# A change to a kernel

A Trainium2 kernel in raw Bass for eight cores. Each change is traced through the code before it is run; then its result is given, and at the end why.

## The inputs

The reference program's inputs, by name, type and shape, before any split over the cores:

~~~text
L0_attn_a_x: float32 [8, 2048, 1024]
L0_attn_a_Wq: float32 [1024, 1024]
L0_attn_a_Wk: float32 [1024, 1024]
L0_attn_a_Wv: float32 [1024, 1024]
L0_attn_b_norm1_w: float32 [1024]
L0_attn_b_Wq: float32 [1024, 1024]
L0_attn_b_Wk: float32 [1024, 1024]
L0_attn_b_Wv: float32 [1024, 1024]
L0_attn_b_beta_w: float32 [1024, 1]
L0_attn_b_beta_b: float32 [1]
L0_attn_b_Wo: float32 [1024, 1024]
L0_attn_b_alpha_logit: float32 [1024]
L0_attn_b_norm2_w: float32 [1024]
L0_attn_b_w_gate: float32 [1024, 2048]
L0_attn_b_w_up: float32 [1024, 2048]
L0_attn_b_w_down: float32 [2048, 1024]
L0_ffn_w_router: float32 [1024]
L0_ffn_W1: float32 [1024, 4096]
L0_ffn_b1: float32 [4096]
L0_ffn_W2: float32 [4096, 1024]
L0_ffn_b2: float32 [1024]
~~~

## The kernel

This version passes the check below. Parts that the changes do not touch are left out, as marked.

~~~python
import numpy as np
import ml_dtypes
from contextlib import ExitStack
import concourse.bass as bass
import concourse.mybir as mybir
from concourse.bass_utils import run_bass_kernel_spmd
F32 = mybir.dt.float32
BF16 = mybir.dt.bfloat16
I32 = mybir.dt.int32
AF = mybir.ActivationFunctionType
ALU = mybir.AluOpType
AX = mybir.AxisListType.X
BF = ml_dtypes.bfloat16
P = 128
B = 8
T = 2048
D = 1024
# ... lines 18 to 21 left out
NT = T // P
ND = D // P
# ... lines 24 to 37 left out
    ii = np.arange(P)[None, :]
# ... lines 39 to 58 left out
SIGNALS = [
# ... lines 60 to 69 left out
    [('a_wvdiag', 1), ('ab_asig', 1), ('ab_m_htr', 16)],
    [('a_wvmm', 1), ('ab_hem', 16), ('ab_m_hev', 16)],
    [('a_ld0', 128), ('ab_htr', 16), ('ab_m_rstd', 4)],
    [('a_ld1', 128), ('ab_hev', 16), ('ab_m_ms', 5)],
# ... lines 74 to 81 stand in the diff
    [('a_ownev', 16), ('ab_ssv', 1)],
    [('a_qmm', 16), ('ab_P0', 4)],
# ... lines 84 to 112 left out
    [('ab_uev0', 16)],
    [('ab_uev1', 16)],
# ... lines 115 to 131 stand in the diff
    [('ab_pk2', 64)],
    [('ab_pk3', 64)],
# ... lines 134 to 175 left out
    [('ab_xst1', 16)],
    [('ab_xst2', 16)],
# ... lines 178 to 184 stand in the diff
    [('ld_fb1', 16)],
    [('ab_m_pow', 1)],
]
class Mem:
# ... lines 189 to 191 left out
    def sb(self, name, shape, dtype):
        return self.es.enter_context(self.nc.sbuf_tensor(name, list(shape), dtype))
    def ps(self, name, shape, dtype=F32):
        return self.es.enter_context(self.nc.psum_tensor(name, list(shape), dtype))
def build_nc():
# ... lines 197 to 199 left out
    wD = {}
    for nm, shape in [('aWq', [D, D]), ('aWk', [D, D]), ('aWv', [D, D]), ('f_router', [1, D]), ('fW1', [D, FF]), ('fb1', [P, FF // P]), ('fW2', [FF, D]), ('fb2', [1, D]), ('b_n1', [P, D // P]), ('bWq', [D, D]), ('bWk', [D, D]), ('bWv', [D, D]), ('b_betaw', [P, D // P]), ('b_betab', [1, 1]), ('bWo', [D, D]), ('b_alpha', [P, D // P]), ('b_n2', [P, D // P]), ('b_gate', [D, HID]), ('b_up', [D, HID]), ('b_down', [HID, D])]:
        wD[nm] = nc.dram_tensor(nm, shape, F32, kind='ExternalInput').ap()
    cD = {}
    for nm, arr in consts.items():
        dt = BF16 if arr.dtype == BF else F32
        cD[nm] = nc.dram_tensor('c_' + nm, list(arr.shape), dt, kind='ExternalInput').ap()
# ... lines 207 to 216 left out
def emit(b, consts, cD, wD, x_all, out, sel_dram, upd_dram, y_dram):
# ... lines 218 to 226 left out
    def sem(name):
        return handles[name]
    def at(name, count):
        return bases[name] + count
    def total(name):
        return totals[name]
# ... lines 233 to 235 left out
    x_tok = b.sb('x_tok', (P, NT * D), F32)
    cS = {}
    for nm, arr in consts.items():
        dt = BF16 if arr.dtype == BF else F32
        cS[nm] = b.sb('cs_' + nm, arr.shape, dt)
    st = {nm: b.sb('st_' + nm, (P, NT), F32) for nm in ['rstd', 'nmr', 'rstd1']}
    ag2 = b.sb('st_ag2', (P, 2 * NT), F32)
    yag = b.sb('yst_ag', (P, 256), F32)
# ... lines 244 to 262 left out
    bn12 = mv[:, 0:12 * NT]
    ab_v8, ab_rec8, ab_sq8 = (dotw[:, k * 2 * NT:(k + 1) * 2 * NT] for k in range(3))
    m_rec, m_score, m_dot, m_a1, m_a2, m_red, m_nb, m_cum = (coef[:, k * NT:(k + 1) * NT] for k in range(8))
# ... lines 266 to 285 stand in the diff
        at_.update(onehot=at_['sdg'], rowv=at_['sdg'] + 4, prm=at_['sdg'] + 5)
    MOD_SHAPE.update(onehot=((P, NT * P), BF16), rowv=((P, 16 * NT), BF16), prm=((P, 18 * NT), F32))
    mod_buf = [{nm: at_kib(f'm{inv}_{nm}', MOD_SHAPE[nm][0], MOD_SHAPE[nm][1], kib) for nm, kib in MOD_AT[inv].items()} for inv in range(2)]
    def stage_psum(name):
        es_ps = ExitStack()
# ... lines 291 to 294 left out
    def fill_rows(g, inv):
        rows = mod_buf[inv]['xn'].bitcast(F32)[:, :].rearrange('p (tt e) -> p tt e', tt=NT)
        g.memset(rows[:, :, D // 2 + 1:SELW // 2], 0.0).then_inc(sem(f'v{inv}_xpad'), 1)
# ... lines 298 to 305 left out
        ii = v.scalar_tensor_tensor(out=dot_scrs[inv][i % 2], in0=x_tok[:, tt * D:(tt + 1) * D], scalar=1.0, in1=r_bcs[inv][:, :],
                                    op0=ALU.mult, op1=ALU.mult, accum_out=m_dot[:, tt:tt + 1])
# ... lines 308 to 310 left out
    def emit_attn_a():
# ... lines 312 to 329 left out
        es_ps = ExitStack()
# ... lines 331 to 335 left out
        es_ps = ExitStack()
# ... lines 337 to 720 left out
    ab_eb = bstat[:, 16:24]
    ab_asig = bstat[:, 24:32]
# ... lines 723 to 725 left out
    ab_bb = bstat[:, 96:97]
# ... lines 727 to 729 left out
    btw16 = bt16[:, :]
    ab_nb = yag[:, 32:48]
    ab_s1 = yag[:, 48:64]
    ab_e1 = yag[:, 64:80]
    n1w = yag[:, 0:8]
    n2w = yag[:, 8:16]
    alph = yag[:, 16:24]
# ... lines 737 to 769 stand in the diff
        L = mod_buf[inv]
        xn, acc, sel_fm, sel_tok, h1q, w1, w2 = (L[k] for k in ('xn', 'acc', 'sel_fm', 'sel_tok', 'h1q', 'w1', 'w2'))
        sdg, cmp_ = L['sdg'], L['cmp']
        b2_bc = b2_bcs[inv]
# ... lines 774 to 779 stand in the diff
        meta_w = xn32[:, :].rearrange('p (tt e) -> p tt e', tt=NT)[:, :, 512]
        sel32 = sel_tok.bitcast(F32)
# ... lines 782 to 786 left out
        es_ps = ExitStack()
# ... lines 788 to 792 left out
        es_ps = ExitStack()
# ... lines 794 to 797 left out
        def mod_gpsimd(g):
# ... lines 799 to 801 left out
            for c in range(8):
                g.indirect_dma_start(out=sel32[:, c * SELW // 2:(c + 1) * SELW // 2], out_offset=None, in_=selv,
                                     in_offset=bass.IndirectOffsetOnAxis(idx_sel[:, c:c + 1], axis=0), bounds_check=bc2_reg,
                                     oob_is_err=True).then_inc(sem(V + f'gat{c}'), 16)
            if inv == 0:
                g.dma_start(out=w2[:, :].rearrange('p (k n) -> p k n', k=ND),
                            in_=wD['fW2'].rearrange('(k p) n -> p k n', p=P)[:, 0:ND, :]).then_inc(sem(V + 'ldw2'), 16)
            for q in range(1, NQ4):
# ... lines 810 to 818 stand in the diff
                    g.dma_start(out=n2w, in_=wD['b_n2']).then_inc(sem('ab_vecs'), 16)
                    g.dma_start(out=alph, in_=wD['b_alpha']).then_inc(sem('ab_vecs'), 16)
                    g.dma_start(out=btw, in_=wD['b_betaw']).then_inc(sem('ab_vecs'), 16)
                    g.dma_start(out=swv_tmp[0:1, 0:1], in_=wD['b_betab']).then_inc(sem('ab_vecs'), 16)
                if inv == 0 and q == 2:
                    g.wait_ge(sem(V + 'h2ev'), at(V + 'h2ev', 16))
                    g.dma_start(out=bwv[:, :].rearrange('p (k n) -> p k n', k=ND), in_=wD['bWv'].rearrange('(k p) n -> p k n', p=P)).then_inc(sem('ab_wv_ld'), 16)
            if inv == 0:
                g.wait_ge(sem('zrow'), at('zrow', 16))
                g.wait_ge(sem(V + 'gidx'), at(V + 'gidx', 1))
                for tt in range(NT):
                    if tt < 8:
                        g.wait_ge(sem(V + f'upd{tt % 2}'), at(V + f'upd{tt % 2}', 16 * (tt // 2 + 1)))
                        g.wait_ge(sem(V + 'xln'), at(V + 'xln', tt + 1))
                    if tt == 8:
# ... lines 834 to 840 stand in the diff
                    g.wait_ge(sem(V + 'h2ev'), at(V + 'h2ev', 48 + 2 * rt + 2))
                    g.indirect_dma_start(out=out, out_offset=bass.IndirectOffsetOnAxis(idx_sel[:, rt:rt + 1], axis=0),
                                         in_=acc[:, rt * D:(rt + 1) * D], in_offset=None, bounds_check=bc2_reg, oob_is_err=True,
                                         compute_op=ALU.add).then_inc(sem(V + 'sadd'), 16)
                g.wait_ge(sem(V + 'sadd'), at(V + 'sadd', 128))
        @blk.sync
        def mod_sync(s):
            s.wait_ge(sem(V + 'xpad'), at(V + 'xpad', 1))
            for tt in range(NT):
                s.wait_ge(sem(V + 'xn'), at(V + 'xn', tt + 1))
                s.dma_start(out=selv[tt * P:(tt + 1) * P, :],
# ... lines 852 to 858 stand in the diff
            else:
                dv = out.rearrange('(tt p) d -> p tt d', p=P)
                xv = x_tok[:, :].rearrange('p (tt d) -> p tt d', tt=NT)
# ... lines 862 to 867 left out
        def mod_vector(v):
# ... lines 869 to 875 left out
            v.reciprocal(out=m_rec[:, :], in_=m_rec[:, :]).then_inc(sem(V + 'inv'), 1)
# ... lines 877 to 898 left out
                ii.then_inc(sem(V + 'cmp'), 1)
            def rank_finish():
# ... lines 901 to 909 left out
                v.tensor_tensor_scan(out=m_cum[:, 1:NT], data0=cS['ones32'][:, 0:NT - 1], data1=m_flag[:, 0:NT - 1],
                                     initial=0.0, op0=ALU.mult, op1=ALU.add).then_inc(sem(V + 'flag'), 1)
# ... lines 912 to 953 left out
                v.wait_ge(sem(V + f'gat{c}'), at(V + f'gat{c}', 16))
            v.tensor_copy(w_sel[:, :], sel_w).then_inc(sem(V + 'meta'), 1)
# ... lines 956 to 962 stand in the diff
                    v.drain()
                if q == 0:
                    v.tensor_tensor(out=a_, in0=h2ps[m % 4][:, :], in1=b2_bc[:, h * 512:(h + 1) * 512],
                                    op=ALU.add).then_inc(sem(V + 'h2ev'), 1)
                else:
                    if q == 1 and h == 0:
# ... lines 969 to 976 stand in the diff
            s.wait_ge(sem(V + 'inv'), at(V + 'inv', 1))
            s.activation(out=st['rstd'][:, :], in_=m_rec[:, :], func=AF.Sqrt).then_inc(sem(V + 'rstd'), 1)
            s.wait_ge(sem(V + 'score'), at(V + 'score', 1))
            s.activation(out=meta_w, in_=m_score[:, :], func=AF.Sigmoid)
            s.wait_ge(sem(V + 'nmr'), at(V + 'nmr', 1))
            for tt in range(NT):
                s.activation(out=xn[:, tt * SELW:tt * SELW + D], in_=x_tok[:, tt * D:(tt + 1) * D], func=AF.Identity,
                             scale=st['rstd'][:, tt:tt + 1], bias=st['nmr'][:, tt:tt + 1]).then_inc(sem(V + 'xn'), 1)
# ... lines 985 to 988 left out
            for q, u, ft, r0, w in ((q, u, *unit) for q in range(NQ4) for u, unit in enumerate(ups[q])):
# ... lines 990 to 994 left out
                             bias=fb1_s[:, q * 8 + ft:q * 8 + ft + 1]).then_inc(sem(V + 'gelu'), 1)
                if q == 1 and u >= 8:
                    rt = u - 8
                    s.wait_ge(sem(V + 'h2ev'), at(V + 'h2ev', 2 * rt + 2))
# ... lines 999 to 1001 left out
        def mod_tensor(t):
# ... lines 1003 to 1015 left out
                t.wait_ge(sem(V + 'cmp'), at(V + 'cmp', NT - J))
# ... lines 1017 to 1022 left out
            t.matmul(pos[:, 0:NT], lhsT=cS['ones32'][:, :], rhs=m_cum[:, :], start=False, stop=True).then_inc(sem(V + 'pos'), 1)
# ... lines 1024 to 1029 left out
            def sel_transpose(c):
# ... lines 1031 to 1033 left out
                for dt in range(ND):
                    ii = t.transpose(out=selps[c % 2][:, dt * P:(dt + 1) * P], in_=sel_tok[:, c * SELW + dt * P:c * SELW + (dt + 1) * P],
                                     identity=cS['ident16'][:, :])
# ... lines 1037 to 1045 stand in the diff
                    if n >= 4:
                        t.wait_ge(sem(V + 'gelu'), at(V + 'gelu', n - 3))
                    for dt in range(ND):
                        ii = t.matmul(h1ps[n % 4][:, 0:w], lhsT=w1[:, dt * D + ft * P:dt * D + (ft + 1) * P],
                                      rhs=sel_fm[:, dt * D + r0:dt * D + r0 + w], start=dt == 0, stop=dt == ND - 1)
# ... lines 1051 to 1068 stand in the diff
    es_mtr.enter_context(nc.psum_tensor('ab_mpad', [P, T], F32))
    mtr = [es_mtr.enter_context(nc.psum_tensor(f'ab_mtr{i}', [P, D], BF16)) for i in range(2)]
    es_mtr.close()
    def m_group_sums(v, lo, hi):
        v.drain()
        for tt in range(lo, hi):
# ... lines 1075 to 1081 left out
        v.reciprocal(out=ab_ms[:, lo:hi], in_=ab_ms[:, lo:hi]).then_inc(sem('ab_m_ms'), 1)
# ... lines 1083 to 1091 left out
    def m_transpose(t, tt):
# ... lines 1093 to 1095 left out
        for dt in range(ND):
            ii = t.transpose(out=mtr[tt % 2][:, dt * P:(dt + 1) * P], in_=m_rot[tt % 2][:, dt * P:(dt + 1) * P],
                             identity=cS['ident16'][:, :])
        ii.then_inc(sem('ab_m_htr'), 1)
    def m_evict(v, tt):
        v.wait_ge(sem('ab_m_htr'), at('ab_m_htr', tt + 1))
        sb, tl = divmod(tt, 4)
        v.tensor_tensor(out=xfm16[:, sb * 4096:(sb + 1) * 4096].rearrange('p (dt t) -> p dt t', dt=ND)[:, :, tl * P:(tl + 1) * P],
                        in0=mtr[tt % 2][:, :].rearrange('p (dt t) -> p dt t', dt=ND),
                        in1=n2w.unsqueeze(2).to_broadcast([P, ND, P]), op=ALU.mult).then_inc(sem('ab_m_hev'), 1)
    def emit_attnb():
        V = 'ab_'
        NSB = 4
        SROWS = NT // 2
# ... lines 1110 to 1120 stand in the diff
        bwq = xt16[:, 8192:16384]
# ... lines 1122 to 1133 stand in the diff
        es_ps = ExitStack()
        bank0h = es_ps.enter_context(nc.psum_tensor('ab_bank0h', [P, 512], BF16))
        es_ps.close()
        dgram = bank[0:4]
        pj = bank[4:8]
# ... lines 1139 to 1143 left out
        def fm_sb(buf, sb, dt, lo=0, hi=512):
            return buf[:, sb * 4096 + dt * 512 + lo:sb * 4096 + dt * 512 + hi]
# ... lines 1146 to 1190 left out
        def attn_b_gpsimd(g):
            g.wait_ge(sem(V + 'hem'), at(V + 'hem', 4))
            g.wait_ge(sem(V + 'xst0'), at(V + 'xst0', 16))
            g.dma_start(out=bwo.rearrange('p (k n) -> p k n', k=ND), in_=wD['bWo'].rearrange('(k p) n -> p k n', p=P)).then_inc(sem(V + 'wo_ld'), 16)
            g.wait_ge(sem(V + 'hem'), at(V + 'hem', 8))
            g.wait_ge(sem(V + 'xst1'), at(V + 'xst1', 16))
            g.dma_start(out=bwq.rearrange('p (k n) -> p k n', k=ND), in_=wD['bWq'].rearrange('(k p) n -> p k n', p=P)).then_inc(sem(V + 'wq_ld'), 16)
        @blk.sync
# ... lines 1199 to 1206 stand in the diff
                s.wait_ge(sem(V + f'xst{j}'), at(V + f'xst{j}', 16))
            for i in range(NT):
# ... lines 1209 to 1213 left out
                if i >= 4:
                    s.wait_ge(sem(V + 'xl'), at(V + 'xl', i - 3))
# ... lines 1216 to 1266 stand in the diff
                                     scalar2=None, op0=ALU.mult)
            ii.then_inc(sem(V + 'wos'), 1)
# ... lines 1269 to 1281 left out
            v.wait_ge(sem(V + 'beta'), at(V + 'beta', 1))
# ... lines 1283 to 1297 left out
                                    in1=cS['ident16'][:, :].unsqueeze(1).to_broadcast([P, 4, P]), op=ALU.add).then_inc(sem(V + 'invTe'), 1)
# ... lines 1299 to 1332 left out
            def o_add(i):
                v.wait_ge(sem(V + 'xl'), at(V + 'xl', i + 1))
                v.wait_ge(sem(V + 'omm'), at(V + 'omm', i + 1))
                for h in range(2):
                    lo = i * D + h * 512
# ... lines 1338 to 1346 left out
            for i in range(NT):
# ... lines 1348 to 1369 left out
                for tt in M_TILES.get(i, ((), ()))[1]:
                    m_evict(v, tt)
            o_add(NT - 1)
            x_stats(NT - 1)
# ... lines 1374 to 1381 stand in the diff
                             scale=asc[:, tt:tt + 1], bias=bsc[:, tt:tt + 1]).then_inc(sem(V + 'hem'), 1)
            def k_evict(n):
# ... lines 1384 to 1409 stand in the diff
            for n in range(64):
                s.wait_ge(sem(V + 'pmm'), at(V + 'pmm', n + 1))
# ... lines 1412 to 1419 left out
            def g_evict(I, j):
                lo = (max(-1, j - 4 * I) + 1) * P
                n = tile_no('g', I, j)
                s.wait_ge(sem(V + 'tmm0'), at(V + 'tmm0', n + 1))
                s.activation(out=g_tile(I, j)[:, lo:512], in_=bankG[:, lo:512], func=AF.Identity).then_inc(sem(V + 'tev0'), 1)
# ... lines 1425 to 1433 left out
            for i in range(NT):
# ... lines 1435 to 1447 left out
                s.activation(out=u_tok[:, i * D + 512:(i + 1) * D], in_=w_ps(i, 1)[:, :], func=AF.Identity).then_inc(sem(V + 'uev1'), 1)
                s.wait_ge(sem(V + f'xrl{i % 4}'), at(V + f'xrl{i % 4}', 16 * (i // 4 + 1)))
                s.activation(out=x_tok[:, i * D:(i + 1) * D], in_=x_tok[:, i * D:(i + 1) * D], func=AF.Identity, scale=ab_s1[:, i:i + 1],
                             bias=ab_nb[:, i:i + 1]).then_inc(sem(V + 'xl'), 1)
# ... lines 1452 to 1457 left out
                        s_evict(I, j)
                for tt in M_TILES.get(i + 1, ((), ()))[0]:
# ... lines 1460 to 1485 stand in the diff
                    for dt in range(ND):
                        t.matmul(bank[2][:, tt:tt + 1], lhsT=fm_tile(h_fm, tt, dt), rhs=btw16[:, dt:dt + 1], start=dt == 0, stop=dt == ND - 1)
                if g == 3:
                    t.wait_ge(sem(V + 'vecs'), at(V + 'vecs', 80))
                    ii = t.matmul(bank[2][:, NT:NT + 1], lhsT=cS['ones32'][0:1, :], rhs=swv_tmp[0:1, 0:1], start=True, stop=True)
# ... lines 1491 to 1512 stand in the diff
                    for dt in range(ND):
                        ii = t.matmul(dgram[g][:, q * P:(q + 1) * P], lhsT=fm_tile(k_fm, k, dt), rhs=fm_tile(k_fm, k, dt),
                                      start=dt == 0, stop=dt == ND - 1)
# ... lines 1516 to 1521 stand in the diff
                    tt, h = divmod(n, 2)
                    for dt in range(ND):
                        ii = t.matmul(pj[n % 4][:, :], lhsT=v_fm[:, dt * T + tt * P:dt * T + (tt + 1) * P],
# ... lines 1525 to 1565 left out
            def kq_tile(kind, I, j):
# ... lines 1567 to 1569 left out
                lo = (jj + 1) * P if kind == 'g' else max(0, jj) * P
# ... lines 1571 to 1580 left out
                    ii = t.transpose(out=mtr[0][:, dt * P:(dt + 1) * P], in_=fm_tile(k_fm, j, dt), identity=cS['ident16'][:, :])
# ... lines 1582 to 1681 left out
    def emit_mlp():
        V = 'ab_'
# ... lines 1684 to 1705 left out
                        v.wait_ge(sem(V + 'm_umm'), at(V + 'm_umm', fi + 1))
# ... lines 1707 to 1709 left out
                        ii.then_inc(sem(V + 'm_pev'), 1)
# ... lines 1711 to 1715 left out
                            v.wait_ge(sem(V + 'm_dmm'), at(V + 'm_dmm', 8 * gidx + 2 * ttl + nh + 1))
# ... lines 1717 to 1731 left out
        def mlp_scalar(s):
# ... lines 1733 to 1746 left out
            s.wait_ge(sem(V + 'm_pev'), at(V + 'm_pev', total(V + 'm_pev')))
            for tt in range(NT - 4, NT - 1):
                xt, mean, var = x_tok[:, tt * D:(tt + 1) * D], ag2[:, 2 * tt:2 * tt + 1], ag2[:, 2 * tt + 1:2 * tt + 2]
# ... lines 1750 to 1779 left out
                            t.wait_ge(sem(V + 'm_pev'), at(V + 'm_pev', fi - 1))
                        for dt in range(ND):
                            ii = t.matmul(psA[2 + ft % 2][:, 0:512], lhsT=wu_buf[:, dt * D + ft * P:dt * D + (ft + 1) * P], rhs=xfm16[:, tb * 4096 + dt * 512:tb * 4096 + (dt + 1) * 512], start=dt == 0, stop=dt == ND - 1)
                        ii.then_inc(sem(V + 'm_umm'), 1)
# ... lines 1784 to 1795 left out
                                    t.wait_ge(sem(V + 'm_pev'), at(V + 'm_pev', gidx * ND + ff + 1))
                                ii = t.matmul(dst, lhsT=prod_t[:, ff * 512 + ttl * P:ff * 512 + (ttl + 1) * P], rhs=wd_buf[:, ff * D + nh * 512:ff * D + (nh + 1) * 512], start=ff == 0, stop=ff == ND - 1)
                            ii.then_inc(sem(V + 'm_dmm'), 1)
        @blk.gpsimd
        def mlp_gpsimd(g):
# ... lines 1801 to 1816 left out
            g.dma_start(out=mod_buf[1]['w1'][:, :].rearrange('p (k n) -> p k n', k=ND),
                        in_=wD['fW1'].rearrange('(k p) n -> p k n', p=P)[:, :, 0:D]).then_inc(sem('v1_ldw1'), 16)
            g.dma_start(out=mod_buf[1]['w2'][:, :].rearrange('p (k n) -> p k n', k=ND),
                        in_=wD['fW2'].rearrange('(k p) n -> p k n', p=P)[:, 0:ND, :]).then_inc(sem('v1_ldw2'), 16)
            for tt in range(NT):
                if tt == NT - 4:
                    g.wait_ge(sem(V + 'm_gmm'), at(V + 'm_gmm', 8 * NTB))
                    load_gate(1)
                    g.wait_ge(sem(V + 'm_umm'), at(V + 'm_umm', 8 * NTB))
                    load_up(1)
                if tt == NT - 1:
                    g.wait_ge(sem(V + 'm_dmm'), at(V + 'm_dmm', 8 * NTB))
                    load_down(1)
                g.wait_ge(sem(V + 'm_xadd'), at(V + 'm_xadd', 2 * (tt + 1)))
                if tt >= 4:
# ... lines 1832 to 1840 stand in the diff
    emit_mod(1)
_CACHE = {}
# ... lines 1843 to 1859 left out
~~~

## The check

Each version is built for the chip and then run in the instruction-level simulator with its race detector on. The run must end, and the outputs must be finite and agree with the reference within bounds. A version can fail by a data race, a semaphore race, a deadlock, NaN or inf, wrong values, a read of memory that it has not written, or a refusal by the build. The simulator fills memory that was never written with NaN and refuses most reads of bytes that still belong to an earlier tile.

## Change 1, to the kernel above

~~~diff
--- before.py
+++ after.py
@@ -74,8 +74,9 @@
     [('a_ld2', 128), ('ab_bmm', 1), ('ab_m_gmm', 64)],
     [('a_ld3', 128), ('ab_bbv', 1), ('ab_m_umm', 64)],
     [('a_ld4', 128), ('ab_beta', 1), ('ab_m_pev', 64)],
-    [('a_ld5', 128), ('ab_vmm', 8)],
-    [('a_ld6', 128), ('ab_vscan', 8)],
+    [('a_ld5', 128), ('ab_vmm', 32)],
+    [('a_ld6', 128), ('ab_vscan', 32)],
+    [('ab_vcast', 32)],
     [('a_ld7', 128), ('ab_kmm', 32)],
     [('a_ownln', 16), ('ab_kev', 32)],
     [('a_owntr', 16), ('ab_dgmm', 4)],
@@ -115,17 +116,22 @@
     [('ab_omm', 16)],
     [('ab_oev', 16)],
     [('ab_xl', 16)],
-    [('ab_xin0', 32)],
-    [('ab_xin1', 32)],
-    [('ab_xin2', 32)],
-    [('ab_xin3', 32)],
+    [('ab_xt0', 16)],
+    [('ab_xt1', 16)],
+    [('ab_xt2', 16)],
+    [('ab_xt3', 16)],
+    [('ab_xt4', 16)],
+    [('ab_xt5', 16)],
+    [('ab_xt6', 16)],
+    [('ab_xt7', 16)],
     [('ab_xin4', 32)],
     [('ab_xin5', 32)],
     [('ab_xin6', 32)],
     [('ab_xin7', 32)],
-    [('ab_rec', 4)],
-    [('ab_sq', 4)],
-    [('ab_asc', 4)],
+    [('ab_rec', 5)],
+    [('ab_sq', 5)],
+    [('ab_asc', 5)],
+    [('ab_btw', 1)],
     [('ab_wd1', 16)],
     [('ab_pk0', 64)],
     [('ab_pk1', 64)],
@@ -178,7 +184,7 @@
     [('ab_xst3', 16)],
     [('zrow', 16)],
     [('v0_ldw1', 64), ('v1_ldw1', 64)],
-    [('v0_ldw2', 64), ('v1_ldw2', 64)],
+    [('v0_ldw2', 80), ('v1_ldw2', 64)],
     [('v0_ldr', 16), ('v1_ldr', 16)],
     [('v0_ldb2', 16), ('v1_ldb2', 16)],
     [('ld_c', 240)],
@@ -266,20 +272,21 @@
     arena = (nc.sbuf_base + 31) // 32 * 32
     def at_kib(name, shape, dtype, kib):
         return nc.alloc_sbuf_tensor_at(name, list(shape), dtype, offset=arena + int(kib * 1024))
-    xfm16 = at_kib('xln_fm', (P, ND * T), BF16, 34)
-    wg_buf = at_kib('wg_buf', (P, ND * D), BF16, 66)
-    xb16 = at_kib('gate_prod', (P, 8192), BF16, 82)
+    xfm16 = at_kib('xln_fm', (P, ND * T), BF16, 66)
+    wg_buf = at_kib('wg_buf', (P, ND * D), BF16, 34)
+    xb16 = at_kib('gate_prod', (P, 8192), BF16, 50)
+    h_fm = at_kib('h_fm', (P, ND * T), BF16, 34)
     wu_buf = at_kib('wu_buf', (P, ND * D), BF16, 98)
     wd_buf = at_kib('wd_buf', (P, ND * D), BF16, 0)
     dot_scr = at_kib('dot_scr', (P, 2 * D), BF16, 116)
     m_rot = [at_kib('m_rot0', (P, D), BF16, 32), at_kib('m_rot1', (P, D), BF16, 134.25)]
     dot_scrs = [[dot_scr[:, 0:D], dot_scr[:, D:2 * D]], [m_rot[0][:, :], m_rot[1][:, :]]]
     r_bcs = [at_kib('r_bc', (P, D), F32, 120), at_kib('r_bc1', (P, D), F32, 130.25)]
-    b2_bcs = [at_kib('b2_bc', (P, D), F32, 124), at_kib('b2_bc1', (P, D), F32, 84)]
+    b2_bcs = [at_kib('b2_bc', (P, D), F32, 124), at_kib('b2_bc1', (P, D), F32, 52)]
     bwk = at_kib('bwk', (P, ND * D), BF16, 100)
     bwv = at_kib('bwv', (P, ND * D), BF16, 116)
     MOD_AT = [dict(xn=0, acc=0, sel_fm=34, w1=50, sel_tok=100, h1q=66, w2=84, sdg=100, cmp=108),
-              dict(xn=34, acc=34, sel_fm=0, w1=16, sel_tok=97.5, h1q=66.25, w2=114, sdg=98, cmp=106)]
+              dict(xn=65, acc=65, sel_fm=0, w1=16, sel_tok=97.5, h1q=34, w2=114, sdg=98, cmp=106)]
     MOD_SHAPE = dict(xn=((P, NT * SELW), BF16), acc=((P, 8 * D), F32), sel_fm=((P, ND * D), BF16), w1=((P, ND * D), BF16),
                      sel_tok=((P, 8 * SELW), BF16), h1q=((P, 8 * D), BF16), w2=((P, ND * D), BF16), sdg=((P, T), F32), cmp=((P, 2 * T), BF16))
     for at_ in MOD_AT:
@@ -737,33 +744,57 @@
     btw = yag[:, 24:32]
     asc = yag[:, 80:96]
     bsc = yag[:, 96:112]
-    def norm_stats(v, j):
-        v.wait_ge(sem(f'ab_xin{j}'), at(f'ab_xin{j}', 32))
-        for tt in (2 * j, 2 * j + 1):
-            v.bn_stats(bn12[:, 12 * tt:12 * tt + 6], x_tok[:, tt * D:tt * D + 512])
-            v.bn_stats(bn12[:, 12 * tt + 6:12 * tt + 12], x_tok[:, tt * D + 512:(tt + 1) * D])
+    NORM_GROUPS = [(0, 4), (4, 6), (6, 8), (8, 12), (12, 16)]
+    def xin(tt):
+        return f'ab_xt{tt}' if tt < 8 else f'ab_xin{tt // 2}'
+    def norm_stats(v, tt):
+        v.wait_ge(sem(xin(tt)), at(xin(tt), total(xin(tt))))
+        v.bn_stats(bn12[:, 12 * tt:12 * tt + 6], x_tok[:, tt * D:tt * D + 512])
+        v.bn_stats(bn12[:, 12 * tt + 6:12 * tt + 12], x_tok[:, tt * D + 512:(tt + 1) * D])
     def norm_group_roots(v, g):
+        lo, hi = NORM_GROUPS[g]
+        n = hi - lo
         v.drain()
-        for tt in range(4 * g, 4 * g + 4):
+        for tt in range(lo, hi):
             v.bn_aggr(ag2[:, 2 * tt:2 * tt + 2], bn12[:, 12 * tt:12 * tt + 12])
         v.drain()
-        var4 = ag2[:, 8 * g + 1:8 * g + 8:2]
-        v.tensor_scalar(out=ab_v8[:, 8 * g:8 * g + 4], in0=var4, scalar1=1e-05, scalar2=None, op0=ALU.add)
-        v.tensor_scalar(out=ab_v8[:, 8 * g + 4:8 * g + 8], in0=var4, scalar1=1.0 + 1e-06, scalar2=1e-11, op0=ALU.mult, op1=ALU.add)
+        var = ag2[:, 2 * lo + 1:2 * hi:2]
+        v.tensor_scalar(out=ab_v8[:, 2 * lo:2 * lo + n], in0=var, scalar1=1e-05, scalar2=None, op0=ALU.add)
+        v.tensor_scalar(out=ab_v8[:, 2 * lo + n:2 * hi], in0=var, scalar1=1.0 + 1e-06, scalar2=1e-11, op0=ALU.mult, op1=ALU.add)
         v.drain()
-        v.reciprocal(out=ab_rec8[:, 8 * g:8 * g + 8], in_=ab_v8[:, 8 * g:8 * g + 8]).then_inc(sem('ab_rec'), 1)
+        v.reciprocal(out=ab_rec8[:, 2 * lo:2 * hi], in_=ab_v8[:, 2 * lo:2 * hi]).then_inc(sem('ab_rec'), 1)
     def norm_sqrt(s, g):
+        lo, hi = NORM_GROUPS[g]
         s.wait_ge(sem('ab_rec'), at('ab_rec', g + 1))
-        s.activation(out=ab_sq8[:, 8 * g:8 * g + 8], in_=ab_rec8[:, 8 * g:8 * g + 8], func=AF.Sqrt).then_inc(sem('ab_sq'), 1)
+        s.activation(out=ab_sq8[:, 2 * lo:2 * hi], in_=ab_rec8[:, 2 * lo:2 * hi], func=AF.Sqrt).then_inc(sem('ab_sq'), 1)
     def norm_scales(v, g):
+        lo, hi = NORM_GROUPS[g]
+        n = hi - lo
         v.wait_ge(sem('ab_sq'), at('ab_sq', g + 1))
-        mean4 = ag2[:, 8 * g:8 * g + 8:2]
-        v.tensor_copy(ab_s1[:, 4 * g:4 * g + 4], ab_sq8[:, 8 * g:8 * g + 4])
-        v.scalar_tensor_tensor(out=ab_nb[:, 4 * g:4 * g + 4], in0=mean4, scalar=-1.0, in1=ab_sq8[:, 8 * g:8 * g + 4],
+        mean = ag2[:, 2 * lo:2 * hi:2]
+        v.tensor_copy(asc[:, lo:hi], ab_sq8[:, 2 * lo + n:2 * hi])
+        v.scalar_tensor_tensor(out=bsc[:, lo:hi], in0=mean, scalar=-1.0, in1=ab_sq8[:, 2 * lo + n:2 * hi],
+                               op0=ALU.mult, op1=ALU.mult).then_inc(sem('ab_asc'), 1)
+        v.tensor_copy(ab_s1[:, lo:hi], ab_sq8[:, 2 * lo:2 * lo + n])
+        v.scalar_tensor_tensor(out=ab_nb[:, lo:hi], in0=mean, scalar=-1.0, in1=ab_sq8[:, 2 * lo:2 * lo + n],
                                op0=ALU.mult, op1=ALU.mult)
-        v.tensor_copy(asc[:, 4 * g:4 * g + 4], ab_sq8[:, 8 * g + 4:8 * g + 8])
-        v.scalar_tensor_tensor(out=bsc[:, 4 * g:4 * g + 4], in0=mean4, scalar=-1.0, in1=ab_sq8[:, 8 * g + 4:8 * g + 8],
-                               op0=ALU.mult, op1=ALU.mult).then_inc(sem('ab_asc'), 1)
+    es_htr = ExitStack()
+    htr = [es_htr.enter_context(nc.psum_tensor(f'ab_ht{i}', [P, D], BF16)) for i in range(2)]
+    es_htr.close()
+    def h_transpose(t, tt):
+        t.wait_ge(sem('ab_hem'), at('ab_hem', tt + 1))
+        if tt >= 2:
+            t.wait_ge(sem('ab_hev'), at('ab_hev', tt - 1))
+        for dt in range(ND):
+            ii = t.transpose(out=htr[tt % 2][:, dt * P:(dt + 1) * P], in_=m_rot[tt % 2][:, dt * P:(dt + 1) * P],
+                             identity=cS['ident16'][:, :])
+        ii.then_inc(sem('ab_htr'), 1)
+    def h_evict(v, tt):
+        v.wait_ge(sem('ab_htr'), at('ab_htr', tt + 1))
+        sb, tl = divmod(tt, 4)
+        v.tensor_tensor(out=h_fm[:, sb * 4096:(sb + 1) * 4096].rearrange('p (dt t) -> p dt t', dt=ND)[:, :, tl * P:(tl + 1) * P],
+                        in0=htr[tt % 2][:, :].rearrange('p (dt t) -> p dt t', dt=ND),
+                        in1=n1w.unsqueeze(2).to_broadcast([P, ND, P]), op=ALU.mult).then_inc(sem('ab_hev'), 1)
     def emit_mod(inv):
         V = f'v{inv}_'
         NQ4 = FF // D
@@ -774,6 +805,11 @@
         ups = [[(ft, a * 256, 256) for a in range(2) for ft in range(8)] + [(ft, 512, 512) for ft in range(8)]]
         ups += [[(ft, h * 512, 512) for h in range(2) for ft in range(8)] for q in range(1, NQ4)]
         up0 = [0, 24, 40, 56]
+        downs = [[(rt, h) for rt in range(8) for h in range(2)] for q in range(NQ4)]
+        if inv == 0:
+            downs[2] = [(rt, h) for h in range(2) for rt in range(8)]
+            downs[3] = [(rt, h) for h in range(2) for rt in range(4)] + [(rt, h) for rt in range(4, 8) for h in range(2)]
+        row_done = [48 + max(u for u, (rt, h) in enumerate(downs[3]) if rt == r) + 1 for r in range(8)]
         mean_f = -32.0 if inv == 0 else -1.0
         selv = sel_dram.ap()
         xn32 = xn.bitcast(F32)
@@ -810,9 +846,15 @@
                 g.wait_ge(sem(V + 'h1mm'), at(V + 'h1mm', up0[q]))
                 g.dma_start(out=w1[:, :].rearrange('p (k n) -> p k n', k=ND),
                             in_=wD['fW1'].rearrange('(k p) n -> p k n', p=P)[:, :, q * D:(q + 1) * D]).then_inc(sem(V + 'ldw1'), 16)
-                g.wait_ge(sem(V + 'h2mm'), at(V + 'h2mm', 16 * q))
-                g.dma_start(out=w2[:, :].rearrange('p (k n) -> p k n', k=ND),
-                            in_=wD['fW2'].rearrange('(k p) n -> p k n', p=P)[:, q * ND:(q + 1) * ND, :]).then_inc(sem(V + 'ldw2'), 16)
+                if inv == 0 and q == 3:
+                    for h in range(2):
+                        g.wait_ge(sem(V + 'h2mm'), at(V + 'h2mm', 40 + 8 * h))
+                        g.dma_start(out=w2[:, :].rearrange('p (k n) -> p k n', k=ND)[:, :, h * 512:(h + 1) * 512],
+                                    in_=wD['fW2'].rearrange('(k p) n -> p k n', p=P)[:, q * ND:(q + 1) * ND, h * 512:(h + 1) * 512]).then_inc(sem(V + 'ldw2'), 16)
+                else:
+                    g.wait_ge(sem(V + 'h2mm'), at(V + 'h2mm', 16 * q))
+                    g.dma_start(out=w2[:, :].rearrange('p (k n) -> p k n', k=ND),
+                                in_=wD['fW2'].rearrange('(k p) n -> p k n', p=P)[:, q * ND:(q + 1) * ND, :]).then_inc(sem(V + 'ldw2'), 16)
                 if inv == 0 and q == 1:
                     g.dma_start(out=bwk[:, :].rearrange('p (k n) -> p k n', k=ND), in_=wD['bWk'].rearrange('(k p) n -> p k n', p=P)).then_inc(sem('ab_wk_ld'), 16)
                     g.dma_start(out=n1w, in_=wD['b_n1']).then_inc(sem('ab_vecs'), 16)
@@ -834,7 +876,7 @@
                         g.wait_ge(sem(V + 'xln'), at(V + 'xln', NT))
                     g.indirect_dma_start(out=x_tok[:, tt * D:(tt + 1) * D], out_offset=None, in_=upd_dram.ap()[0:1 + P * min(tt + 1, 8), :],
                                          in_offset=bass.IndirectOffsetOnAxis(idx_add[:, tt:tt + 1], axis=0), bounds_check=bcz_reg,
-                                         oob_is_err=True, compute_op=ALU.add).then_inc(sem(f'ab_xin{tt // 2}'), 16)
+                                         oob_is_err=True, compute_op=ALU.add).then_inc(sem(xin(tt)), 16)
             else:
                 g.wait_ge(sem(V + 'xst'), at(V + 'xst', 64))
                 for rt in range(8):
@@ -852,7 +894,7 @@
                             in_=xn32[:, tt * SELW // 2:(tt + 1) * SELW // 2]).then_inc(sem(V + f'xnst{tt // 4}'), 16)
             if inv == 0:
                 for rt in range(8):
-                    s.wait_ge(sem(V + 'h2ev'), at(V + 'h2ev', 48 + 2 * rt + 2))
+                    s.wait_ge(sem(V + 'h2ev'), at(V + 'h2ev', row_done[rt]))
                     if rt >= 2:
                         s.wait_ge(sem(V + f'upd{rt % 2}'), at(V + f'upd{rt % 2}', 16 * (rt // 2)))
                     s.dma_start(out=upd_dram.ap()[1 + rt * P:1 + (rt + 1) * P, :], in_=acc[:, rt * D:(rt + 1) * D]).then_inc(sem(V + f'upd{rt % 2}'), 16)
@@ -956,7 +998,7 @@
             v.wait_ge(sem(V + 'ldb2'), at(V + 'ldb2', 16))
             for m in range(64):
                 q, u = divmod(m, 16)
-                rt, h = divmod(u, 2)
+                rt, h = downs[q][u]
                 v.wait_ge(sem(V + 'h2mm'), at(V + 'h2mm', m + 1))
                 a_ = acc[:, rt * D + h * 512:rt * D + (h + 1) * 512]
                 if u == 0:
@@ -969,8 +1011,19 @@
                         v.wait_ge(sem(V + 'scl'), at(V + 'scl', rt + 1))
                     v.scalar_tensor_tensor(out=a_, in0=h2ps[m % 4][:, :], scalar=w_sel[:, rt:rt + 1], in1=a_,
                                            op0=ALU.mult, op1=ALU.add).then_inc(sem(V + 'h2ev'), 1)
-                if inv == 0 and m == 61:
-                    norm_stats(v, 0)
+                if inv == 0 and m >= 55:
+                    if m < 59:
+                        norm_stats(v, m - 55)
+                    if m == 58:
+                        norm_group_roots(v, 0)
+                    if m == 59:
+                        norm_scales(v, 0)
+                    if m == 61:
+                        v.wait_ge(sem('ab_vecs'), at('ab_vecs', 80))
+                    if m >= 61:
+                        h_evict(v, m - 61)
+            if inv == 0:
+                h_evict(v, 3)
         @blk.scalar
         def mod_scalar(s):
             s.activation(out=st['rstd1'][:, 0:1], in_=cS['eps_ln'][:, :], func=AF.Sqrt)
@@ -1037,9 +1090,9 @@
                 ii.then_inc(sem(V + 'selt'), 1)
             for c in range(2):
                 sel_transpose(c)
-            for q in range(NQ4):
-                t.wait_ge(sem(V + 'ldw1'), at(V + 'ldw1', 16 * (q + 1)))
-                for u, (ft, r0, w) in enumerate(ups[q]):
+            def up_units(q, us):
+                for u in us:
+                    ft, r0, w = ups[q][u]
                     n = up0[q] + u
                     if q == 0 and ft == 0:
                         t.wait_ge(sem(V + 'selev'), at(V + 'selev', (r0 + w) // P))
@@ -1051,18 +1104,41 @@
                     ii.then_inc(sem(V + 'h1mm'), 1)
                     if q == 0 and u in (1, 3, 5, 7, 9, 11):
                         sel_transpose(2 + u // 2)
-                t.wait_ge(sem(V + 'ldw2'), at(V + 'ldw2', 16 * (q + 1)))
-                for u in range(16):
+            def down_units(q, us):
+                last = up0[q + 1] if q + 1 < NQ4 else 72
+                for u in us:
                     m = 16 * q + u
-                    rt, h = divmod(u, 2)
-                    if u % 8 == 0:
-                        t.wait_ge(sem(V + 'gelu'), at(V + 'gelu', up0[q + 1] - 8 + u if q + 1 < NQ4 else 64 + u))
+                    rt, h = downs[q][u]
+                    if rt % 4 == 0 and h == 0:
+                        t.wait_ge(sem(V + 'gelu'), at(V + 'gelu', last - 8 + 2 * rt - (inv == 0)))
                     if m >= 4:
                         t.wait_ge(sem(V + 'h2ev'), at(V + 'h2ev', m - 3))
                     for ff in range(8):
+                        if inv == 0 and rt % 4 == 0 and h == 0 and ff == 7:
+                            t.wait_ge(sem(V + 'gelu'), at(V + 'gelu', last - 8 + 2 * rt))
                         ii = t.matmul(h2ps[m % 4][:, :], lhsT=h1q[:, ff * D + rt * P:ff * D + (rt + 1) * P],
                                       rhs=w2[:, ff * D + h * 512:ff * D + (h + 1) * 512], start=ff == 0, stop=ff == 7)
                     ii.then_inc(sem(V + 'h2mm'), 1)
+            for q in range(NQ4):
+                t.wait_ge(sem(V + 'ldw1'), at(V + 'ldw1', 16 * (q + 1)))
+                if inv == 0 and q == 3:
+                    up_units(q, range(0, 8))
+                    t.wait_ge(sem(V + 'ldw2'), at(V + 'ldw2', 64))
+                    down_units(q, range(0, 4))
+                    t.wait_ge(sem(V + 'ldw2'), at(V + 'ldw2', 80))
+                    down_units(q, range(4, 8))
+                    up_units(q, range(8, 16))
+                    down_units(q, range(8, 14))
+                    h_transpose(t, 0)
+                    down_units(q, range(14, 15))
+                    h_transpose(t, 1)
+                    down_units(q, range(15, 16))
+                    h_transpose(t, 2)
+                    h_transpose(t, 3)
+                else:
+                    up_units(q, range(len(ups[q])))
+                    t.wait_ge(sem(V + 'ldw2'), at(V + 'ldw2', 16 * (q + 1)))
+                    down_units(q, range(16))
     emit_attn_a()
     emit_mod(0)
     es_mtr = ExitStack()
@@ -1110,11 +1186,12 @@
         v_fm = at_kib('v_fm', (P, ND * T), BF16, 0)
         q_fm = at_kib('q_fm', (P, ND * T), BF16, 0)
         u_tok = at_kib('u_tok', (P, NT * D), BF16, 98)
-        h_fm = at_kib('h_fm', (P, ND * T), BF16, 66)
         gq3 = at_kib('gq3', (P, 15 * 512), BF16, 0)
-        k_tok = at_kib('k_tok', (P, 8 * D), BF16, 66)
-        s_st = at_kib('s_st', (P, ND * D), BF16, 82)
-        k_fm = at_kib('k_fm', (P, ND * T), BF16, 34)
+        k_tok = at_kib('k_tok', (P, 8 * D), BF16, 34)
+        s_st = at_kib('s_st', (P, ND * D), BF16, 50)
+        k_fm = at_kib('k_fm', (P, ND * T), BF16, 66)
+        v_scr = [at_kib('v_scr0', (P, 512), F32, 98), at_kib('v_scr1', (P, 512), F32, 132)]
+        v_last = yag[:, 144:152]
         inv_mt = at_kib('inv_mt', (P, NT * P), BF16, 130)
         xt16 = x_tok.bitcast(BF16)
         bwo = xt16[:, 0:8192]
@@ -1122,12 +1199,6 @@
         inv_pt = xt16[:, 14 * 2048:14 * 2048 + 512]
         inv_p = xt16[:, 15 * 2048:16 * 2048]
         ab_ssm = ab_ss[:, 16:32]
-        es_ps = ExitStack()
-        big = [es_ps.enter_context(nc.psum_tensor(f'ab_big{i}', [P, T], F32)) for i in range(2)]
-        es_ps.close()
-        es_ps = ExitStack()
-        htr = [es_ps.enter_context(nc.psum_tensor(f'ab_ht{i}', [P, D], BF16)) for i in range(2)]
-        es_ps.close()
         es_ps = ExitStack()
         bank = [es_ps.enter_context(nc.psum_tensor(f'ab_bank{i}', [P, 512], F32)) for i in range(8)]
         es_ps.close()
@@ -1199,8 +1270,8 @@
         def attn_b_sync(s):
             xv_ = x_tok[:, :].rearrange('p (tt d) -> p tt d', tt=NT)
             yv_ = y_dram.ap().rearrange('(tt p) d -> p tt d', p=P)
-            for k in range(8):
-                s.wait_ge(sem(V + f'xin{k}'), at(V + f'xin{k}', 32))
+            for tt in (0, 1, 2, 3, 4, 5, 6, 7, 9, 11, 13, 15):
+                s.wait_ge(sem(xin(tt)), at(xin(tt), total(xin(tt))))
             for j in range(4):
                 s.dma_start(out=yv_[:, 4 * j:4 * j + 4, :], in_=xv_[:, 4 * j:4 * j + 4, :]).then_inc(sem(V + f'xst{j}'), 16)
             for j in range(4):
@@ -1216,51 +1287,45 @@
                 s.dma_start(out=x_tok[:, i * D:(i + 1) * D], in_=y_dram[i * P:(i + 1) * P, :]).then_inc(sem(V + f'xrl{i % 4}'), 16)
         @blk.vector
         def attn_b_vector(v):
-            def h_evict(tt):
-                v.wait_ge(sem(V + 'htr'), at(V + 'htr', tt + 1))
-                sb, tl = divmod(tt, 4)
-                v.tensor_tensor(out=h_fm[:, sb * 4096:(sb + 1) * 4096].rearrange('p (dt t) -> p dt t', dt=ND)[:, :, tl * P:(tl + 1) * P],
-                                in0=htr[tt % 2][:, :].rearrange('p (dt t) -> p dt t', dt=ND),
-                                in1=n1w.unsqueeze(2).to_broadcast([P, ND, P]), op=ALU.mult).then_inc(sem(V + 'hev'), 1)
-            v.wait_ge(sem(V + 'vecs'), at(V + 'vecs', 80))
-            v.tensor_copy(btw16, btw)
-            norm_stats(v, 1)
-            norm_group_roots(v, 0)
-            norm_scales(v, 0)
-            h_evict(0)
-            h_evict(1)
-            h_evict(2)
-            h_evict(3)
-            norm_stats(v, 2)
-            norm_stats(v, 3)
+            def v_scan(g, c):
+                n = ND * g + c
+                v.wait_ge(sem(V + 'vmm'), at(V + 'vmm', n + 1))
+                if n >= 2:
+                    v.wait_ge(sem(V + 'vcast'), at(V + 'vcast', n - 1))
+                scr = v_scr[n % 2]
+                v.tensor_tensor_scan(out=scr[:, :], data0=ab_eb[:, c:c + 1].to_broadcast([P, 512]), data1=pj[n % 4][:, :],
+                                     initial=0.0 if g == 0 else v_last[:, c:c + 1], op0=ALU.mult, op1=ALU.add).then_inc(sem(V + 'vscan'), 1)
+                v.drain()
+                v.tensor_copy(v_last[:, c:c + 1], scr[:, 511:512])
+            for tt in (4, 5):
+                norm_stats(v, tt)
             norm_group_roots(v, 1)
             norm_scales(v, 1)
-            norm_stats(v, 4)
-            h_evict(4)
-            h_evict(5)
-            norm_stats(v, 5)
-            norm_group_roots(v, 2)
-            h_evict(6)
-            norm_scales(v, 2)
-            h_evict(7)
-            norm_stats(v, 6)
-            norm_stats(v, 7)
-            norm_group_roots(v, 3)
-            for tt in (8, 9, 10):
-                h_evict(tt)
-            norm_scales(v, 3)
-            h_evict(11)
-            for tt in range(12, NT):
-                h_evict(tt)
             v.wait_ge(sem(V + 'asig'), at(V + 'asig', 1))
             v.tensor_scalar(out=ab_eb[:, :], in0=ab_asig[:, :], scalar1=-1.0, scalar2=1.0, op0=ALU.mult, op1=ALU.add)
-            v.drain()
-            v.wait_ge(sem(V + 'bmm'), at(V + 'bmm', 1))
-            v.tensor_copy(ab_bb[:, 0:1], bank[2][:, NT:NT + 1]).then_inc(sem(V + 'bbv'), 1)
+            for tt in (6, 7):
+                norm_stats(v, tt)
+            norm_group_roots(v, 2)
+            norm_scales(v, 2)
+            h_evict(v, 4)
+            h_evict(v, 5)
             for c in range(ND):
-                v.wait_ge(sem(V + 'vmm'), at(V + 'vmm', c + 1))
-                v.tensor_tensor_scan(out=v_fm[:, c * T:(c + 1) * T], data0=ab_eb[:, c:c + 1].to_broadcast([P, T]), data1=big[c % 2][:, :],
-                                     initial=0.0, op0=ALU.mult, op1=ALU.add).then_inc(sem(V + 'vscan'), 1)
+                v_scan(0, c)
+                if c in (2, 3):
+                    h_evict(v, c + 4)
+            for g in range(1, NSB):
+                if g < NSB - 1:
+                    for tt in range(4 * g + 4, 4 * g + 8):
+                        norm_stats(v, tt)
+                    norm_group_roots(v, g + 2)
+                    norm_scales(v, g + 2)
+                else:
+                    v.wait_ge(sem(V + 'bmm'), at(V + 'bmm', 1))
+                    v.tensor_copy(ab_bb[:, 0:1], bank[2][:, NT:NT + 1]).then_inc(sem(V + 'bbv'), 1)
+                for c in range(ND):
+                    v_scan(g, c)
+                    if g < NSB - 1 and c < 4:
+                        h_evict(v, 4 * g + 4 + c)
             v.wait_ge(sem(V + 'wo_ld'), at(V + 'wo_ld', 16))
             for dt in range(ND):
                 ii = v.tensor_scalar(out=bwo[:, dt * D:(dt + 1) * D], in0=bwo[:, dt * D:(dt + 1) * D], scalar1=ab_asig[:, dt:dt + 1],
@@ -1374,8 +1439,9 @@
         @blk.scalar
         def attn_b_scalar(s):
             def h_tile(tt):
-                if tt % 4 == 0:
-                    s.wait_ge(sem(V + 'asc'), at(V + 'asc', tt // 4 + 1))
+                for g, (lo, hi) in enumerate(NORM_GROUPS):
+                    if tt == lo:
+                        s.wait_ge(sem(V + 'asc'), at(V + 'asc', g + 1))
                 if tt >= 2:
                     s.wait_ge(sem(V + 'htr'), at(V + 'htr', tt - 1))
                 s.activation(out=m_rot[tt % 2][:, :], in_=x_tok[:, tt * D:(tt + 1) * D], func=AF.Identity,
@@ -1384,26 +1450,31 @@
                 sb, c = divmod(n, ND)
                 s.wait_ge(sem(V + 'kmm'), at(V + 'kmm', n + 1))
                 s.activation(out=fm_sb(k_fm, sb, c), in_=pj[n % 4][:, :], func=AF.Identity).then_inc(sem(V + 'kev'), 1)
+            def v_cast(n):
+                g, c = divmod(n, ND)
+                s.wait_ge(sem(V + 'vscan'), at(V + 'vscan', n + 1))
+                s.activation(out=v_fm[:, c * T + g * 512:c * T + (g + 1) * 512], in_=v_scr[n % 2][:, :],
+                             func=AF.Identity).then_inc(sem(V + 'vcast'), 1)
             norm_sqrt(s, 0)
             for tt in range(4):
                 h_tile(tt)
-            norm_sqrt(s, 1)
-            h_tile(4)
-            h_tile(5)
+            s.wait_ge(sem(V + 'vecs'), at(V + 'vecs', 80))
+            s.activation(out=btw16, in_=btw, func=AF.Identity).then_inc(sem(V + 'btw'), 1)
+            s.activation(out=ab_asig[:, :], in_=alph, func=AF.Sigmoid).then_inc(sem(V + 'asig'), 1)
+            root_at = {5: 1, 8: 2, 13: 3, 21: 4}
+            tile_at = {5: (4, 5), 7: (6, 7), 12: (8,), 13: (9,), 14: (10,), 15: (11,), 20: (12,), 21: (13,), 22: (14,), 23: (15,)}
             for g in range(4):
                 for u in range(8):
-                    if g + 2 < 4 and u == 5:
-                        norm_sqrt(s, g + 2)
                     k_evict(8 * g + u)
+                    if 8 * g + u + 1 in root_at:
+                        norm_sqrt(s, root_at[8 * g + u + 1])
+                    for tt in tile_at.get(8 * g + u, ()):
+                        h_tile(tt)
                     if g == 3 and u == 1:
-                        s.wait_ge(sem(V + 'vecs'), at(V + 'vecs', 80))
-                        s.activation(out=ab_asig[:, :], in_=alph, func=AF.Sigmoid).then_inc(sem(V + 'asig'), 1)
                         s.wait_ge(sem(V + 'bbv'), at(V + 'bbv', 1))
                         s.activation(out=ab_beta[:, :], in_=bank[2][:, 0:NT], func=AF.Sigmoid, bias=ab_bb[:, 0:1]).then_inc(sem(V + 'beta'), 1)
-                    if g + 1 < 4 and u in (1, 3):
-                        h_tile(4 * g + 6 + u // 2)
-                    if g + 2 < 4 and u in (6, 7):
-                        h_tile(4 * g + 8 + u - 6)
+                for c in range(ND):
+                    v_cast(ND * g + c)
             s.wait_ge(sem(V + 'ssv'), at(V + 'ssv', 1))
             s.activation(out=ab_kn, in_=ab_ssm, func=AF.Sqrt)
             s.drain()
@@ -1460,26 +1531,31 @@
                     m_normalize(s, tt)
         @blk.tensor
         def attn_b_tensor(t):
-            def h_transpose(tt):
-                t.wait_ge(sem(V + 'hem'), at(V + 'hem', tt + 1))
-                if tt >= 2:
-                    t.wait_ge(sem(V + 'hev'), at(V + 'hev', tt - 1))
-                for dt in range(ND):
-                    ii = t.transpose(out=htr[tt % 2][:, dt * P:(dt + 1) * P], in_=m_rot[tt % 2][:, dt * P:(dt + 1) * P],
-                                     identity=cS['ident16'][:, :])
-                ii.then_inc(sem(V + 'htr'), 1)
             def k_unit(n):
                 sb, c = divmod(n, ND)
-                if n >= 4:
+                if c >= 4:
                     t.wait_ge(sem(V + 'kev'), at(V + 'kev', n - 3))
+                elif sb >= 1:
+                    t.wait_ge(sem(V + 'vscan'), at(V + 'vscan', n - 3))
                 for dt in range(ND):
                     ii = t.matmul(pj[n % 4][:, :], lhsT=bwk[:, dt * D + c * P:dt * D + (c + 1) * P], rhs=fm_sb(h_fm, sb, dt),
                                   start=dt == 0, stop=dt == ND - 1)
                 ii.then_inc(sem(V + 'kmm'), 1)
+            def v_unit(n):
+                sb, c = divmod(n, ND)
+                if c >= 4:
+                    t.wait_ge(sem(V + 'vscan'), at(V + 'vscan', n - 3))
+                else:
+                    t.wait_ge(sem(V + 'kev'), at(V + 'kev', ND * sb + c + 5))
+                for dt in range(ND):
+                    ii = t.matmul(pj[n % 4][:, :], lhsT=bwv[:, dt * D + c * P:dt * D + (c + 1) * P], rhs=fm_sb(h_fm, sb, dt),
+                                  start=dt == 0, stop=dt == ND - 1)
+                ii.then_inc(sem(V + 'vmm'), 1)
+            turn_at = {6: 4, 7: 5}
+            turn_v = {3: 6, 4: 7, 8: 8, 9: 9, 10: 10, 11: 11, 16: 12, 17: 13, 18: 14, 19: 15}
             t.wait_ge(sem('v0_h2ev'), at('v0_h2ev', 64))
-            for tt in range(4):
-                h_transpose(tt)
             t.wait_ge(sem(V + 'wk_ld'), at(V + 'wk_ld', 16))
+            t.wait_ge(sem(V + 'btw'), at(V + 'btw', 1))
             for g in range(4):
                 t.wait_ge(sem(V + 'hev'), at(V + 'hev', 4 * g + 4))
                 for tt in range(4 * g, 4 * g + 4):
@@ -1491,22 +1567,15 @@
                     ii.then_inc(sem(V + 'bmm'), 1)
                 for u in range(8):
                     k_unit(8 * g + u)
-                    if g + 1 < 4 and u in (1, 2, 4, 6):
-                        h_transpose(4 * g + 4 + (1, 2, 4, 6).index(u))
-            t.wait_ge(sem(V + 'wv_ld'), at(V + 'wv_ld', 16))
-            for c in range(ND):
-                if c == 0:
-                    t.wait_ge(sem(V + 'beta'), at(V + 'beta', 1))
-                elif c == 1:
-                    t.wait_ge(sem(V + 'kev'), at(V + 'kev', 32))
-                else:
-                    t.wait_ge(sem(V + 'vscan'), at(V + 'vscan', c - 1))
-                for sb in range(NSB):
-                    for dt in range(ND):
-                        ii = t.matmul(big[c % 2][:, sb * 512:(sb + 1) * 512], lhsT=bwv[:, dt * D + c * P:dt * D + (c + 1) * P],
-                                      rhs=fm_sb(h_fm, sb, dt), start=dt == 0, stop=dt == ND - 1)
-                ii.then_inc(sem(V + 'vmm'), 1)
-            t.wait_ge(sem(V + 'vscan'), at(V + 'vscan', ND - 1))
+                    if 8 * g + u in turn_at:
+                        h_transpose(t, turn_at[8 * g + u])
+                if g == 0:
+                    t.wait_ge(sem(V + 'wv_ld'), at(V + 'wv_ld', 16))
+                for c in range(ND):
+                    v_unit(8 * g + c)
+                    if 8 * g + c in turn_v:
+                        h_transpose(t, turn_v[8 * g + c])
+            t.wait_ge(sem(V + 'beta'), at(V + 'beta', 1))
             for g in range(4):
                 for q in range(4):
                     k = 4 * g + q
@@ -1516,6 +1585,8 @@
                 ii.then_inc(sem(V + 'dgmm'), 1)
             t.wait_ge(sem(V + 'wos'), at(V + 'wos', 1))
             def proj_unit(n):
+                if n == 0:
+                    t.wait_ge(sem(V + 'vcast'), at(V + 'vcast', 4 * ND))
                 if n >= 4:
                     t.wait_ge(sem(V + 'pev'), at(V + 'pev', n - 3))
                 if n < 32:
@@ -1832,9 +1903,8 @@
                     g.wait_ge(sem(V + f'pk{tt % 4}'), at(V + f'pk{tt % 4}', 16 * (tt // 4)))
                 g.dma_start(out=x_tok[:, tt * D:(tt + 1) * D], in_=y_dram[tt * P:(tt + 1) * P, :],
                             accum_op=ALU.add).then_inc(sem(V + f'pk{tt % 4}'), 16)
-            g.wait_ge(sem(V + 'm_umm'), at(V + 'm_umm', total(V + 'm_umm')))
+            g.wait_ge(sem(V + 'm_dmm'), at(V + 'm_dmm', total(V + 'm_dmm')))
             fill_rows(g, 1)
-            g.wait_ge(sem(V + 'm_pev'), at(V + 'm_pev', total(V + 'm_pev')))
             g.dma_start(out=b2_bcs[1][:, :], in_=wD['fb2'][0, :].partition_broadcast(P)).then_inc(sem('v1_ldb2'), 16)
     emit_attnb()
     emit_mlp()
~~~

### Trace

1. Hunks in order, no judgement.
- SIGNALS: vmm/vscan grow to 32, `ab_vcast`, `ab_xt0..7` and `ab_btw` are new, rec/sq/asc become 5, `v0_ldw2` goes 64 to 80.
- SBUF map: xfm16 66, wg_buf 34, xb16 50, h_fm 34, b2_bc1 52, inv 1 xn/acc 65, h1q 34.
- Norm helpers go per tile with five groups; h_transpose/h_evict/htr are hoisted.
- emit_mod: `downs`, `row_done`, two half-width w2 loads at q=3, early norm and h_evict work, and interleaved up/down units on TensorE.
- attnb: k_fm 66, k_tok 34, s_st 50, new v_scr and v_last, 512-wide V scans, casts on ScalarE, `big` removed.
- mlp: fill_rows and the b2 load wait on m_dmm, and the m_pev wait is gone.

2. SBUF map. h_fm 34..66 KiB covers sel_fm (34..50) and w1 (50..66) of inv 0. The first write, h_evict 0, waits `ab_htr` 1, and that transpose follows every up unit on TensorE, so both are dead. k_fm 66..98 covers h1q and w2, dead after `t.wait_ge(sem('v0_h2ev'), at('v0_h2ev', 64))`. v_scr0 at 98..100 covers the w2 tail, also dead. v_scr1 at 132..134 lies above bwv (116..132). v_fm 0..32 covers acc, which the upd DMAs read. v_scan 0 comes after norm_stats(7), whose `ab_xt7` DMA followed the last upd waits, and v_cast waits vscan. Closed.

3. Inv 1. Can xn at 65 hit gate_prod (50..66)? Row 0 spans 65 to about 67 KiB. The pad memset now waits total m_dmm, the last reads of prod, and x_tok statistics for xn also need those sums. xn is 33 KiB, so the end is at 98, above the start of sel_tok at 97.5, but the gathers into sel_tok wait for the xn stores.

4. `downs` and `row_done`. downs[3] is u0-3 = (0..3, h0), u4-7 = (0..3, h1), then rows 4..7. row_done[0]=53, row_done[3]=56, row_done[4]=58, row_done[7]=64. At m=55 VectorE has raised h2ev to 56 before norm_stats(0), so the stores of rows 0..3 can all issue, and xt0..xt3 arrive without needing m≥56. No cycle on the printed waits. How `xln` is raised is left out.

5. Gelu waits at q=3: last=72. Row 0 waits 63, then 64 before ff=7. Row 4 waits 71, then 72. Units run ft 0..7, so only ft 7 is pending at the weaker wait. At q=0, last=24: row 0 waits 15 then 16. Right. Overwriting h1q at q=3 follows h1mm 57, which TensorE reaches after all q=2 downs.

6. The w2 loads at q=3. downs[2] is h-major: m 32..39 read columns of h=0, m 40..47 those of h=1. GpSimd does `g.wait_ge(sem(V + 'h2mm'), at(V + 'h2mm', 40 + 8 * h))`, so half 0 is issued after h2mm 40 and half 1 after 48. The overwrites are safe. Completion: both do `.then_inc(sem(V + 'ldw2'), 16)`. Before them the count is 48 (q=0,1,2), so half 0 alone should bring 64 and half 1 80.
TensorE does down q=2 (h2mm to 48), up units 0..7 of q=3, then `t.wait_ge(sem(V + 'ldw2'), at(V + 'ldw2', 64))`.
Question: is half 0 known to have landed before half 1 is issued? GpSimd's only wait between the two DMAs is h2mm 48. h2mm 48 is raised by the last q=2 down, which needed ldw2 48 only. Nothing waits 64 before half 1 starts. Both may be in flight on one semaphore.
The Trainium skill's DMA page says that up to 16 engines finish independently, that DMAs on one queue are not ordered in completion, and that two in-flight DMAs sharing a semaphore let a wait for the first pass on increments of the second. For example, 9 from half 0 plus 7 from half 1 make 64, while TensorE reads w2 columns 0..511 not yet written.
In the earlier form each load of q waited h2mm 16*q, which itself needed ldw2 16*q, so loads never overlapped; that protection is lost here. This suspicion does not close.

7. Compare the other shared DMA semaphores. `ab_vecs` has five DMAs but every wait is 80, the total. xin4..7 wait the total 32. Tiles 0..7, now awaited singly, got one semaphore each. upd0/upd1 have the `rt >= 2` wait between reuses. So ldw2 at 64 is the only intermediate wait found with a second increment in flight.

8. Early transposes. h_transpose 0 waits hem 1, so ScalarE has finished its gelus. htr occupies two banks from a fresh stack; whether these are h1ps or h2ps banks is in left-out lines. If h1ps, the hem wait covers the last reads; no finding is drawn.
m_rot0 32..34 and m_rot1 134.25 do not meet acc, bwk or bwv. n1w is covered by the vecs 80 wait at m=61.

9. attnb pipeline. pj bank reuse: k_unit 8 waits vscan 5, the scan of v_unit 4 in bank 0; v_unit 0 waits kev 5, k_unit 4's eviction; v_unit 4 waits vscan 1. Right.
v_scan n waits vcast n-1, so scr n%2 was cast. The drain covers the copy into v_last.
Cycle check: h_tile 6 after k_evict 7 waits htr 5, from h_transpose 4 after k_unit 6. h_transpose 6 after v_unit 3 needs hev 5, and h_evict 4 precedes v_scan 0.
Middle: h_tile 10 after k_evict 14 waits htr 9, from h_transpose 8 after v_unit 8, needing kev 13, already reached. h_tile 11 waits htr 10; h_transpose 9 needs hev 8. h_transpose 10 needs hev 9, from h_evict 8 after v_scan 8 (vcast 7). Last: h_tile 15 after k_evict 23 waits htr 14, from h_transpose 13 after v_unit 17. No cycle.
Norm groups 3 and 4 are rooted at k_evict 12 and 20, matching VectorE's g=1 and g=2.

10. Operand legality: the scan has data0 in SBUF, data1 in PSUM and output in fp32 SBUF, so one PSUM tensor input. The btw cast on ScalarE is awaited through `ab_btw`. bank[2] is read for bbv and beta before dgram, which waits beta. Whether yag 144:152 is free rests partly on unseen lines.

11. Weighing. The one printed fault is step 6: wait 64 on `v0_ldw2` can be met by increments of either half load, since no wait on 64 stands between them. It is structural on every schedule where the detector tests order, and comes before attnb. The stale w2 read is its consequence. Forecast: the run is refused for a semaphore race. The remaining doubt is whether the detector treats same-queue GpSimd DMAs as ordered.

Verdict before the run: it fails with a semaphore race (chance of passing: 25 in 100).

### Result

The version failed with a semaphore race.

~~~text
SemaphoreRace: PE (I-5398) waits for semaphore $227 v0_ldw2 >= 64, which can be met by Pool (I-3461) (incremented it to 64) and also by Pool (I-3463) (incremented it to 80): on hardware the wait may pass after either.
~~~

## Trying a fix

Step 6 found this fault. The PE wait I-5398 is the `v0_ldw2` wait for 64; Pool I-3461 is half 0 raising it to 64, and Pool I-3463 is half 1 raising it to 80. Half 1 must be issued only after 64 has been reached.

~~~diff
--- before.py
+++ after.py
@@ -850,4 +850,5 @@
                     for h in range(2):
                         g.wait_ge(sem(V + 'h2mm'), at(V + 'h2mm', 40 + 8 * h))
+                        g.wait_ge(sem(V + 'ldw2'), at(V + 'ldw2', 48 + 16 * h))
                         g.dma_start(out=w2[:, :].rearrange('p (k n) -> p k n', k=ND)[:, :, h * 512:(h + 1) * 512],
                                     in_=wD['fW2'].rearrange('(k p) n -> p k n', p=P)[:, q * ND:(q + 1) * ND, h * 512:(h + 1) * 512]).then_inc(sem(V + 'ldw2'), 16)
~~~

For half 0 the new wait is 48, already met. For half 1 it is 64, so its increments follow all those that the TensorE wait counts. Half 0 needs nothing from half 1, so no cycle arises, and the totals and the memory map stay as they are. The main risk is a second fault hidden behind this one, in the early transposes' PSUM banks or in the left-out lines. Chance of passing: 76 in 100.

The patched version passed the check.

The run confirms that holding half 1 until `ldw2` reaches 64 removes the race, and no second fault showed; the patched version was not run on a chip. The patch cures the fault. It gives up having both halves in flight at once, while the split and the early start on half 0 stay. A semaphore of its own for half 1, awaited before `down_units(q, range(4, 8))`, would keep that overlap.

## Why change 1 failed

The deciding rule is on the Trainium skill's DMA page: two DMAs in flight must not share a semaphore that is waited on at an intermediate count. The passing kernel loaded w2 once per q behind `at(V + 'h2mm', 16 * q)`, a count raised by downs that had already waited for the load before.

A chip could be harmed too: the 16 engines' increments arrive separately, so parts of both halves can satisfy the wait and PE reads stale q=2 weights (not run).

The trace in hindsight. The forecast before the run of change 1 was right, and step 6, which decided it, holds. The doubt in step 11, whether two DMAs from GpSimd count as ordered, is settled: the checker does not let the wait for 64 rely on it. Steps 4, 8 and 10 leaned in part on left-out lines (`xln`, the banks under htr, `yag[:, 144:152]`); the failing run did not test them, and the patched version, which leaves those lines alone, passed the check. Step 7, which found no other wait of this kind, agrees with that pass.

To carry over. When one DMA load is split into pieces that are awaited separately, check whether the next piece can be issued before the previous one is known to have landed. If it can, an intermediate count on a shared semaphore proves nothing about which piece landed.
